# Pacing of the GpSimd queue's indirect scatters in the FFN phase: idle memsets in place of matmul-count waits

A Trainium2 kernel in raw Bass, reviewed for correctness before it was run.

## The reference

~~~python
import numpy as np
import jax
import jax.numpy as jnp
def _softmax(x, axis=-1):
    return jax.nn.softmax(x, axis=axis)
def _gelu(x):
    return jax.nn.gelu(x, approximate=True)
def _silu(x):
    return jax.nn.silu(x)
def _sigmoid(x):
    return jax.nn.sigmoid(x)
def _layernorm(x, axis=-1, eps=1e-05):
    m = jnp.mean(x, axis=axis, keepdims=True)
    v = jnp.var(x, axis=axis, keepdims=True)
    return (x - m) / jnp.sqrt(v + eps)
def _scatter_add(tgt, idx, src, axis=0):
    return tgt.at[idx].add(src)
def _segment_sum(src, seg, n):
    return jax.ops.segment_sum(src, seg, n)
kernel_name = 'mk_seq_preln_d1_jaxref_r8_f91847'
def setup_inputs(seed: int=0):
    np.random.seed(seed)
    _w = jnp.asarray
    def _L0_attn_setup():
        import jax, jax.numpy as jnp
        import numpy as np
        H = 8
        LN_EPS = 1e-05
        key = jax.random.key(seed)
        ks = jax.random.split(key, 4)
        B, S, D = (4, 256, 128)
        x = jax.random.normal(ks[0], (B, S, D), dtype=jnp.float32)
        sc = 1.0 / np.sqrt(D)
        Wq = jax.random.normal(ks[1], (D, D), dtype=jnp.float32) * sc
        Wk = jax.random.normal(ks[2], (D, D), dtype=jnp.float32) * sc
        Wv = jax.random.normal(ks[3], (D, D * H), dtype=jnp.float32) * sc
        return {'x': x, 'Wq': Wq, 'bq': jnp.zeros((D,), jnp.float32), 'Wk': Wk, 'bk': jnp.zeros((D,), jnp.float32), 'Wv': Wv, 'bv': jnp.zeros((D * H,), jnp.float32), 'gamma': jnp.ones((D,), jnp.float32), 'beta': jnp.zeros((D,), jnp.float32)}
    _L0_attn_in = _L0_attn_setup()
    def _L0_ffn_setup():
        import jax, jax.numpy as jnp
        import numpy as np
        E = 8
        TOP_K = 2
        D = 128
        DFF = 4 * D
        key = jax.random.key(seed)
        ks = jax.random.split(key, 6)
        b, s = (4, 128)
        x = jax.random.normal(ks[0], (b, s, D), dtype=jnp.float32)
        centroids = jax.random.normal(ks[1], (E, D), dtype=jnp.float32)
        W1 = jax.random.normal(ks[2], (E, D, DFF), dtype=jnp.float32) * (1.0 / np.sqrt(D))
        b1 = jax.random.normal(ks[3], (E, DFF), dtype=jnp.float32) * 0.01
        W2 = jax.random.normal(ks[4], (E, DFF, D), dtype=jnp.float32) * (1.0 / np.sqrt(DFF))
        b2 = jax.random.normal(ks[5], (E, D), dtype=jnp.float32) * 0.01
        return {'x': x, 'centroids': centroids, 'W1': W1, 'b1': b1, 'W2': W2, 'b2': b2}
    _L0_ffn_in = _L0_ffn_setup()
    _d = {'L0_attn_x': _L0_attn_in['x'], 'L0_attn_Wq': _L0_attn_in['Wq'], 'L0_attn_bq': _L0_attn_in['bq'], 'L0_attn_Wk': _L0_attn_in['Wk'], 'L0_attn_bk': _L0_attn_in['bk'], 'L0_attn_Wv': _L0_attn_in['Wv'], 'L0_attn_bv': _L0_attn_in['bv'], 'L0_attn_gamma': _L0_attn_in['gamma'], 'L0_attn_beta': _L0_attn_in['beta'], 'L0_ffn_centroids': _L0_ffn_in['centroids'], 'L0_ffn_W1': _L0_ffn_in['W1'], 'L0_ffn_b1': _L0_ffn_in['b1'], 'L0_ffn_W2': _L0_ffn_in['W2'], 'L0_ffn_b2': _L0_ffn_in['b2']}
    _x0 = _d['L0_attn_x']
    _d['L0_attn_x'] = jax.random.normal(jax.random.fold_in(jax.random.key(seed), 1), (32, 256, 128), dtype=_x0.dtype)
    del _x0
    return _d
def reference(L0_attn_x, L0_attn_Wq, L0_attn_bq, L0_attn_Wk, L0_attn_bk, L0_attn_Wv, L0_attn_bv, L0_attn_gamma, L0_attn_beta, L0_ffn_centroids, L0_ffn_W1, L0_ffn_b1, L0_ffn_W2, L0_ffn_b2):
    def _L0_attn_ref(x, Wq, bq, Wk, bk, Wv, bv, gamma, beta):
        import jax, jax.numpy as jnp
        import numpy as np
        H = 8
        LN_EPS = 1e-05
        B, S, D = x.shape
        dk = D // H
        mu = jnp.mean(x, axis=-1, keepdims=True)
        var = jnp.mean(jnp.square(x - mu), axis=-1, keepdims=True)
        xn = (x - mu) * jax.lax.rsqrt(var + LN_EPS) * gamma + beta
        q = (xn @ Wq + bq).reshape(B, S, H, dk).transpose(0, 2, 1, 3)
        k = (xn @ Wk + bk).reshape(B, S, H, dk).transpose(0, 2, 1, 3)
        v = (xn @ Wv + bv).reshape(B, S, H, D).transpose(0, 2, 1, 3)
        scores = jnp.einsum('bhsd,bhtd->bhst', q, k) / jnp.sqrt(jnp.asarray(dk, x.dtype))
        p = jax.nn.softmax(scores, axis=-1)
        att = jnp.einsum('bhst,bhtd->bhsd', p, v)
        out = att.reshape(S, B, D, H).sum(axis=-1).reshape(B, S, D)
        return out
    def _L0_ffn_ref(x, centroids, W1, b1, W2, b2):
        import jax, jax.numpy as jnp
        import numpy as np
        E = 8
        TOP_K = 2
        D = 128
        DFF = 4 * D
        b, s, d = x.shape
        u = x.reshape(b * s, d)
        n = u.shape[0]
        gates = jax.nn.sigmoid(u @ centroids.T)
        if TOP_K < E:
            topk_vals, topk_idx = jax.lax.top_k(gates, TOP_K)
            mask = jnp.zeros_like(gates).at[jnp.arange(n)[:, None], topk_idx].set(topk_vals)
            gates = mask / jnp.sum(mask, axis=-1, keepdims=True)
        h = jax.nn.gelu(jnp.einsum('nd,edf->enf', u, W1) + b1[:, None, :], approximate=False)
        outs = jnp.einsum('enf,efd->end', h, W2) + b2[:, None, :]
        out = jnp.einsum('ne,end->nd', gates, outs)
        return out.reshape(b, s, d)
    x = L0_attn_x
    x = x + _L0_attn_ref(_layernorm(x, axis=-1), L0_attn_Wq, L0_attn_bq, L0_attn_Wk, L0_attn_bk, L0_attn_Wv, L0_attn_bv, L0_attn_gamma, L0_attn_beta)
    x = x + _L0_ffn_ref(_layernorm(x, axis=-1), L0_ffn_centroids, L0_ffn_W1, L0_ffn_b1, L0_ffn_W2, L0_ffn_b2)
    return x
_drawn_inputs = setup_inputs
def setup_inputs(seed=0):
    import zlib
    import numpy as np
    out = dict(_drawn_inputs(seed))
    spreads = {'L0_attn_bq': (0.0, 0.1),
     'L0_attn_bk': (0.0, 0.8),
     'L0_attn_bv': (0.0, 0.1),
     'L0_attn_gamma': (1.0, 0.2),
     'L0_attn_beta': (0.0, 0.1)}
    factors = {'L0_ffn_b1': 8.0, 'L0_ffn_b2': 8.0}
    for name, (base, spread) in spreads.items():
        noise = np.random.default_rng([zlib.crc32(name.encode()), seed]).standard_normal(out[name].shape)
        drawn = base * np.exp(spread * noise) if base else spread * noise
        out[name] = jnp.asarray(drawn.astype(out[name].dtype))
    for name, factor in factors.items():
        out[name] = (out[name] * factor).astype(out[name].dtype)
    return out
~~~

## The kernel before

This version passed the check below.

Parts that the change does not touch are left out, as marked.

~~~python
from contextlib import ExitStack
import concourse.bass as bass
from concourse import mybir
ALU = mybir.AluOpType
ACT = mybir.ActivationFunctionType
AX = mybir.AxisListType
F32 = mybir.dt.float32
F32R = mybir.dt.float32r
BF16 = mybir.dt.bfloat16
I32 = mybir.dt.int32
U32 = mybir.dt.uint32
P = 128
B, S, D = 32, 256, 128
H = 8
DK = D // H
EPS = 1e-5
TILES = B * S // P
RING = 4
M_ROW = 96
E = 8
DFF = 4 * D
FC = DFF // P
TOP_K = 2
SLOTS = 512
ROWS = B * S
REGION = ROWS + SLOTS
FFN_TILES = (ROWS * TOP_K + E * (SLOTS - 1)) // SLOTS
EARLY_PAIRS = 11
EARLY_TILES = (EARLY_PAIRS * 512 * TOP_K - E * (SLOTS - 1)) // SLOTS
LATE_TILES = FFN_TILES - EARLY_TILES
FIRST_LATE = min(EARLY_TILES, 13)
WIDTH = D + 2
def build(nc, x_in, Wq, bq, Wk, bk, Wv, bv, gamma, beta, cent, W1, b1, W2, b2, out):
    with ExitStack() as ctx:
        def sb(name, shape, dt=F32):
            return ctx.enter_context(nc.sbuf_tensor(name, shape, dt))
        def sem(name):
            return ctx.enter_context(nc.semaphore(name))
# ... lines 39 to 103 left out
        expert_n = sb("expert_n", [P, E])
        region_i = sb("region_i", [P, E], I32)
        region = sb("region", [P, E])
        token_i = sb("token_i", [P, 4], I32)
        token = sb("token", [P, 4])
        total = sb("total", [P, E])
        tiles_i = sb("tiles_i", [P, 2, E], I32)
        tiles_f = sb("tiles_f", [P, E])
        tiles_end = sb("tiles_end", [P, E])
        ones_e = sb("ones_e", [P, E])
        done = sb("done", [P, E])
        base = sb("base", [P, E])
        tile_i = sb("tile_i", [P, FFN_TILES], I32)
        tile_n = sb("tile_n", [P, FFN_TILES])
        passed = sb("passed", [P, FFN_TILES, E])
        passed_end = sb("passed_end", [P, FFN_TILES, E])
        tile_e = sb("tile_e", [P, FFN_TILES])
        tile_start = sb("tile_start", [P, FFN_TILES])
        tile_k = sb("tile_k", [P, FFN_TILES])
        tile_row = sb("tile_row", [P, FFN_TILES])
        rest = sb("rest", [P, 512])
        table = sb("table", [P, FFN_TILES, 2], I32)
        pad_start = sb("pad_start", [P, E], I32)
        pad_rows = sb("pad_rows", [P, SLOTS // P, WIDTH])
        slots = nc.dram_tensor("slots", (E * REGION + SLOTS, WIDTH), F32).ap()
        comb = nc.dram_tensor("comb", (P, TILES, TOP_K, D), F32).ap()
        w_split = nc.dram_tensor("w_split", (E, P, 2, 2, DFF), F32).ap()
        w_lo = sb("w_lo", [P, 2, DFF], F32R)
        b_all = sb("b_all", [P, E, FC + 1])
        b_cur = [sb(f"b_cur{n}", [P, FC + 1]) for n in range(4)]
        gate_row = [sb(f"gate_row{n}", [P, SLOTS // P, 2]) for n in range(4)]
        ps_max = [ctx.enter_context(nc.psum_tensor(f"ps_max{n}", [P, 2, S], F32)) for n in range(2)]
        ps_st = [ctx.enter_context(nc.psum_tensor(f"ps_st{n}", [P, 2, S], F32)) for n in range(2)]
        ps_av = ctx.enter_context(nc.psum_tensor("ps_av", [P, 2, S], F32))
        ps_proj = ctx.enter_context(nc.psum_tensor("ps_proj", [P, 512], F32))
        ps_mv = ctx.enter_context(nc.psum_tensor("ps_mv", [P, 512], F32))
        ps_route = ctx.enter_context(nc.psum_tensor("ps_route", [P, 512], F32))
        norm_loaded, qk_loaded, v_loaded = sem("norm_loaded"), sem("qk_loaded"), sem("v_loaded")
        qk_ready, wv_ready = sem("qk_ready"), sem("wv_ready")
        const_ready, dve_const = sem("const_ready"), sem("dve_const")
        q_rest_ready, k_rest_ready = sem("q_rest_ready"), sem("k_rest_ready")
        v_rest_ready = sem("v_rest_ready")
        x_loaded = [sem(f"x_loaded{n}") for n in range(2)]
        bn_ready = sem("bn_ready")
        mv_ready = sem("mv_ready")
        var_ready = sem("var_ready")
        rstd_ready = sem("rstd_ready")
        shift_ready, shift2_ready = sem("shift_ready"), sem("shift2_ready")
        z_ready = sem("z_ready")
        zT_ready = sem("zT_ready")
        xnT_ready = sem("xnT_ready")
        q_proj, k_proj, v_proj = sem("q_proj"), sem("k_proj"), sem("v_proj")
        q_hi_ready, q_lo_ready = sem("q_hi_ready"), sem("q_lo_ready")
        k_hi_ready, k_lo_ready = sem("k_hi_ready"), sem("k_lo_ready")
        v_ready = sem("v_ready")
        stack_placed = [sem(f"stack_placed{n}") for n in range(RING)]
        m_placed = [sem(f"m_placed{n}") for n in range(RING)]
        smax_ready = sem("smax_ready")
        smax_reduced = sem("smax_reduced")
        maxT_ready = sem("maxT_ready")
        neg_maxT_ready = sem("neg_maxT_ready")
        st_ready = sem("st_ready")
        exp_done = sem("exp_done")
        av_done = sem("av_done")
        att_ready = sem("att_ready")
        rden_ready = sem("rden_ready")
        att_n_ready = sem("att_n_ready")
        x1_ready = sem("x1_ready")
        out_stored = sem("out_stored")
        b_loaded = sem("b_loaded")
        tabling, early_ready, late_ready = sem("tabling"), sem("early_ready"), sem("late_ready")
        padded = sem("padded")
        y_loaded = [sem(f"y_loaded{n}") for n in range(4)]
        w1_loaded = [sem(f"w1_loaded{n}") for n in range(2)]
        w2_loaded = [sem(f"w2_loaded{n}") for n in range(2)]
        raw1_loaded, raw2_loaded = sem("raw1_loaded"), sem("raw2_loaded")
        w1_hi_ready, w1_lo_ready, w1_saved = sem("w1_hi_ready"), sem("w1_lo_ready"), sem("w1_saved")
        w2_hi_ready, w2_lo_ready, w2_saved = sem("w2_hi_ready"), sem("w2_lo_ready"), sem("w2_saved")
        comb_loaded = [sem(f"comb_loaded{n}") for n in range(4)]
        pair_summed, summed = sem("pair_summed"), sem("summed")
        b_placed = [sem(f"b_placed{n}") for n in range(4)]
        yT2_psum, y_hi_ready, y_lo_ready = sem("yT2_psum"), sem("y_hi_ready"), sem("y_lo_ready")
        h_psum, h_f32_ready, h_hi_ready, h_lo_ready = sem("h_psum"), sem("h_f32_ready"), sem("h_hi_ready"), sem("h_lo_ready")
        o_psum, oT_ready, o_tok_psum, res_ready = sem("o_psum"), sem("oT_ready"), sem("o_tok_psum"), sem("res_ready")
        added = [sem(f"added{n}") for n in range(4)]
        gate_row_ready = sem("gate_row_ready")
        paused = sem("paused")
        cent_loaded = sem("cent_loaded")
        centT_psum, centT_ready = sem("centT_psum"), sem("centT_ready")
        iota_ready = sem("iota_ready")
        floats_ready = sem("floats_ready")
        route_const = sem("route_const")
        bn2_ready, mv2_ready = sem("bn2_ready"), sem("mv2_ready")
        var2_ready, rstd2_ready = sem("var2_ready"), sem("rstd2_ready")
        y_ready, y_copied = sem("y_ready"), sem("y_copied")
        yT_psum, yT_ready = sem("yT_psum"), sem("yT_ready")
        logits_ready, expn_ready = sem("logits_ready"), sem("expn_ready")
        gating = sem("gating")
        picked_ready = sem("picked_ready")
        rank_ready = sem("rank_ready")
        filled, slots_known = sem("filled"), sem("slots_known")
        scattered = [[sem(f"scattered{n}_{k}") for k in range(TOP_K)] for n in range(2)]
        GATING = 11
        def wait(eng, s, value):
            if not isinstance(value, int) or value > 0:
                eng.wait_ge(s, value)
        class Period:
            def __init__(self, i, r):
                self.i, self.r, self.fixed = i, r, isinstance(i, int)
                self.odd = r % 2 == 1
            def batch(self, lag):
                o = self.r - lag
                b = self.i * 4 + o
                if self.fixed and not 0 <= b < B:
                    return None
                return b, self.i + o // 4, o % 4
            def pair(self, lead):
                o = self.r + lead
                assert o % 2 == 0
                n = self.i * 2 + o // 2
                if self.fixed and not 0 <= n < B // 2:
                    return None
                return n, (o // 2) % 2
            def expert(self, lag):
                e = self.i - lag
                return None if self.fixed and not 0 <= e < E else e
        def same_parity(t, lead):
            return t.i + (t.r + lead) // 4
        def periods(eng, body, end=35):
            for j in range(-4, 12):
                body(Period(j // 4, j % 4))
            with eng.Fori(3, 6) as i:
                for r in range(4):
                    body(Period(i, r))
            for j in range(24, end):
                body(Period(j // 4, j % 4))
        def ps_k(t, n):
            return ps_mv[:] if t.fixed and n == 0 else ps_proj[:]
        def cols(t, first, count):
            pattern = "p h t s -> p (h t s)" if len(t.shape) == 4 else "p h s -> p (h s)"
            return t[:].rearrange(pattern)[:, first * 512:(first + count) * 512]
        w_raw = Wv_raw[:].rearrange("p (w f) -> p w f", w=2)
        w_hi = bv_raw[:].bitcast(F32R).rearrange("p (w f) -> p w f", w=2)
        h_f32 = [cols(probs[1], n, 1) for n in range(2)]
        oT = [cols(probs[1], 2 + n, 1) for n in range(2)]
        res = [cols(probs[1], 4 + n, 1) for n in range(4)]
        rows = SLOTS // P * WIDTH
        y_tile = [probs[b][:].rearrange("p h t s -> p (h t s)")[:, c:c + rows].rearrange("p (c w) -> p c w", w=WIDTH)
                  for b, c in ((0, 0), (0, rows), (0, 2 * rows), (0, 3 * rows))]
        w1_buf = [cols(q_stack[0], 2 * n, 2) for n in range(2)]
        w2_buf = [cols(q_stack[1], 2 * n, 2) for n in range(2)]
        w1_hi, w1_lo = [w[:, 0:DFF] for w in w1_buf], [w[:, DFF:] for w in w1_buf]
        w2_hi, w2_lo = [w[:, 0:DFF] for w in w2_buf], [w[:, DFF:] for w in w2_buf]
        pairs = [probs[n // 2][:].rearrange("p h t s -> p (h t s)")[:, n % 2 * 2048:n % 2 * 2048 + 2048].rearrange(
            "p (c k d) -> p c k d", c=8, k=TOP_K) for n in range(4)]
        y_hi = [cols(q_stack[2], n, 1) for n in range(2)]
        y_lo = [cols(q_stack[2], 2 + n, 1) for n in range(2)]
        h_hi = [[cols(k_stack[n], f, 1) for f in range(FC)] for n in range(2)]
        h_lo = [[cols(k_stack[2 + n], f, 1) for f in range(FC)] for n in range(2)]
        ps_h = [ps_st[n][:].rearrange("p a s -> p (a s)") for n in range(2)] + [ps_mv[:], ps_av[:].rearrange("p a s -> p (a s)")]
        ps_o = [ps_max[n][:].rearrange("p a s -> p (a s)") for n in range(2)]
        ps_y = ps_proj[:]
        ps_t = ps_route[:]
        class Step:
            def __init__(self, i, r):
                self.i, self.r, self.fixed = i, r, isinstance(i, int)
                step = 4 * i + r if self.fixed else FFN_TILES
                self.first, self.start = step == -1, step == 0
                self.early = self.round(35 + step, 35)
                self.drain = self.round(34 + step, 35)
                self.last = self.round(34, 34) if step in (-1, 0) else None
            def round(self, j, first):
                return Period(j // 4, j % 4) if first <= j <= 40 else None
            def tile(self, lead):
                o = self.r + lead
                n = self.i * 4 + o
                if self.fixed and not 0 <= n < FFN_TILES:
                    return None
                return n, self.i + o // 4, o % 4
        def steps(eng, body):
            last = (FFN_TILES - 3) // 4
            for t in range(-2, 12):
                body(Step(t // 4, t % 4))
            with eng.Fori(3, last) as i:
                for r in range(4):
                    body(Step(i, r))
            for t in range(4 * last, FFN_TILES + 2):
                body(Step(t // 4, t % 4))
        def since(n, back):
# ... lines 293 to 299 left out
        def _(sp):
# ... lines 301 to 323 left out
            def load_w1(n, r):
                e = expert_of(n)
                if since(n, 2):
                    sp.wait_ge(h_psum, 4 * (n - 1))
                sp.dma_start(w1_buf[r % 2].bitcast(F32), split_of(e, 0)).then_inc(w1_loaded[r % 2], 16)
            def load_y(n, i, r):
# ... lines 330 to 380 left out
                if t.r == 0 and t.expert(0) is not None:
                    if t.fixed and t.i == 0:
                        sp.wait_ge(wv_ready, 2)
                    wait(sp, w1_lo_ready, t.i)
                    sp.dma_start(w_raw[:, 0, :], W1[bass.ds(t.i, 1)].rearrange("e d f -> d (e f)")).then_inc(raw1_loaded, 16)
                if t.r == 1 and t.expert(1) is not None:
                    wait(sp, w2_lo_ready, t.i)
                    save_split(t.i - 1, 1, w2_saved)
                if t.r == 2 and t.expert(0) is not None:
                    wait(sp, w2_lo_ready, t.i)
                    sp.dma_start(w_raw[:, 1, :], W2[bass.ds(t.i, 1)].rearrange("e (p f) d -> p (e f d)", p=P)).then_inc(raw2_loaded, 16)
                if t.r == 3 and t.expert(0) is not None:
                    wait(sp, w1_lo_ready, t.i + 1)
                    save_split(t.i, 0, w1_saved)
            sp.dma_start(b_all[:, :, 0:FC], b1.rearrange("e (p f) -> p e f", p=P),
                         allow_slow_non_contiguous=True).then_inc(b_loaded, 16)
            sp.dma_start(b_all[:, :, FC:FC + 1], b2.rearrange("e (p o) -> p e o", o=1),
                         allow_slow_non_contiguous=True).then_inc(b_loaded, 16)
            periods(sp, body)
            sp.wait_ge(early_ready, 1)
            sp.wait_ge(w1_saved, 32 * E)
            sp.wait_ge(st_ready, 8 * 29)
            load_w1(0, 0)
            def load(t):
                step = t.i * 4 + t.r
                if t.tile(2):
                    load_y(*t.tile(2))
                if t.tile(1):
                    n, i, r = t.tile(1)
                    e = expert_of(n)
                    if since(n, 4):
                        sp.wait_ge(oT_ready, n - 3)
                    elif not since(n, 1):
                        sp.wait_ge(b_loaded, 32)
                    sp.dma_start(b_cur[r][:], b_all[:, bass.ds(e, 1), :].rearrange("p a b -> p (a b)")).then_inc(b_placed[r], 16)
                if t.tile(2) and since(t.tile(2)[0], 1):
                    load_w1(t.tile(2)[0], t.r + 2)
                if t.tile(1):
                    if since(n, 2):
                        sp.wait_ge(o_psum, n - 1)
                    elif not since(n, 1):
                        sp.wait_ge(w2_saved, 32 * E)
                        sp.wait_ge(st_ready, 8 * 30)
                    sp.dma_start(w2_buf[r % 2].bitcast(F32), split_of(e, 1)).then_inc(w2_loaded[r % 2], 16)
                if t.fixed and 7 <= step <= 10:
                    if step == 7:
                        sp.wait_ge(late_ready, 1)
                    for e in range(2 * step - 14, 2 * step - 12):
                        pad(e)
            steps(sp, load)
            for r in range(4):
                sp.wait_ge(added[r], 64 * ((FFN_TILES - r + 3) // 4))
            for q in range(8):
                if q >= 4:
                    sp.wait_ge(summed, q - 3)
                sp.dma_start(pairs[q % 4], comb[:, 8 * q:8 * q + 8, :, :]).then_inc(comb_loaded[q % 4], 16)
            sp.wait_ge(out_stored, 16 * 8)
        @block.gpsimd
        def _(pool):
            pool.memset(minus_half[:], -0.5).then_inc(const_ready, 1)
            pool.memset(ident[:], 0.0).then_inc(const_ready, 1)
            pool.wait_ge(const_ready, 2)
            pool.affine_select(out=ident[:], in_=ident[:], compare_op=ALU.not_equal, fill=1.0, base=0,
                               pattern=[[-1, P]], channel_multiplier=1).then_inc(const_ready, 1)
            def set_stack(n):
                pool.memset(k_stack[n][:].bitcast(F32), 1.0).then_inc(k_rest_ready, 1)
            def set_v_and_route():
                for n in range(2):
                    pool.memset(v_aug[n][:], 1.0).then_inc(v_rest_ready, 1)
                pool.iota(expert_i[:], pattern=[[1, E]], base=0, channel_multiplier=0).then_inc(iota_ready, 1)
                pool.iota(region_i[:], pattern=[[REGION, E]], base=0, channel_multiplier=0).then_inc(iota_ready, 1)
                pool.iota(token_i[:], pattern=[[TOP_K, 4]], base=0, channel_multiplier=TOP_K * TILES).then_inc(iota_ready, 1)
                pool.iota(tile_i[:], pattern=[[1, FFN_TILES]], base=0, channel_multiplier=0).then_inc(iota_ready, 1)
                pool.memset(ones_bf[:], 1.0).then_inc(route_const, 1)
                pool.memset(ones_e[:], 1.0).then_inc(route_const, 1)
                pool.memset(picked[:], 0.0).then_inc(route_const, 1)
                pool.memset(pad_rows[:], 0.0).then_inc(route_const, 1)
                pool.wait_ge(route_const, 4)
                pool.affine_select(out=before[:], in_=ones_bf[:], compare_op=ALU.is_gt, fill=0.0, base=0,
                                   pattern=[[1, P]], channel_multiplier=-1).then_inc(route_const, 1)
                pool.memset(pad_rows[:, :, D + 1].bitcast(I32), 2 * TOP_K * ROWS).then_inc(route_const, 1)
            def by_part(w, which):
                return w[:, which, :].rearrange("p (f u) -> p f u", f=FC)
            def raw_by_part(which):
                pattern = "p (u f) -> p f u" if which == 0 else "p (f u) -> p f u"
                return w_raw[:, which, :].rearrange(pattern, f=FC)
            pauses = [0]
            def pause():
                wait(pool, paused, pauses[0])
                pauses[0] += 1
                pool.memset(rest[:], 0.0).then_inc(paused, 1)
            def split_hi(which):
                ones = ones_e[:, 0:1].unsqueeze(2).to_broadcast([P, FC, P])
                return pool.tensor_tensor(by_part(w_hi, which), raw_by_part(which), ones, ALU.mult)
            def split_lo(which):
                return pool.tensor_tensor(by_part(w_lo, which), raw_by_part(which), by_part(w_hi, which).bitcast(F32), ALU.subtract)
            def body(t):
                ln1 = None if t.odd else t.pair(4)
                ln2 = t.pair(-5) if t.odd else None
                if ln1:
                    wait(pool, var_ready, ln1[0] + 1)
                    wait(pool, z_ready, ln1[0])
                    pool.tensor_tensor(rstd[:], var_e[:], minus_half[:], ALU.pow).then_inc(rstd_ready, 1)
                    wait(pool, rstd_ready, ln1[0] + 1)
                    pool.tensor_tensor(shift[:], neg_mean[:], rstd[:], ALU.mult).then_inc(shift_ready, 1)
                k, pr = (0, t.pair(-9)) if t.odd else (1, t.pair(-10))
                nb = t.batch(3)
                step = 4 * t.i + t.r - 35 if t.fixed else -1
                def scatter(first, last):
                    if not pr:
                        return
                    n, par_s = pr
                    if first == 0:
                        known = n + 1 if t.fixed else pool.to_reg(n + 1)
                        groups = 0 if not nb else 2 * nb[0] + 2 if t.fixed else pool.to_reg(2 * nb[0] + 2)
                        pool.wait_ge(const_ready, 3)
                        pool.wait_ge(slots_known, known)
                        if nb:
                            pool.wait_ge(av_done, groups)
                    for c in range(first, last):
                        pool.indirect_dma_start(slots, bass.IndirectOffsetOnAxis(slot_idx[par_s][:, k, c:c + 1], 0),
                                                y_row[par_s][k][:, c, :], None).then_inc(scattered[par_s][k], 16)
                        if step >= 1 and c % 2 == 1:
                            pause()
                scatter(0, 4)
                if nb:
                    b, bi, slot = nb
                    par = slot % 2
                    wait(pool, rden_ready, b + 1)
                    pool.tensor_tensor(att_n[par][:], att[par][:, :, :, 0:DK],
                                       rden[par][:].unsqueeze(3).to_broadcast([P, 2, 8, DK]),
                                       ALU.mult).then_inc(att_n_ready, 1)
                if nb:
                    wait(pool, att_n_ready, b + 1)
                    xs = X1[:, bass.ds(b * 2, 2), :]
                    pool.tensor_tensor(xs, xs, att_n[par][:].rearrange("p g m d -> p g (m d)"),
                                       ALU.add).then_inc(x1_ready, 1)
                if ln2:
                    wait(pool, var2_ready, ln2[0] + 1)
                    wait(pool, y_ready, ln2[0])
                    pool.tensor_tensor(rstd2[:], var2[:], minus_half[:], ALU.pow).then_inc(rstd2_ready, 1)
                if ln2:
                    wait(pool, rstd2_ready, ln2[0] + 1)
                    pool.tensor_tensor(shift2[:], neg_mean2[:], rstd2[:], ALU.mult).then_inc(shift2_ready, 1)
                if t.r == 1 and t.expert(0) is not None:
                    wait(pool, w1_saved, 32 * t.i)
                    wait(pool, raw1_loaded, 16 * (t.i + 1))
                    split_hi(0).then_inc(w1_hi_ready, 1)
                if t.r == 2 and t.expert(0) is not None:
                    wait(pool, w1_hi_ready, t.i + 1)
                    split_lo(0).then_inc(w1_lo_ready, 1)
                if t.r == 3 and t.expert(0) is not None:
                    wait(pool, w2_saved, 32 * t.i)
                    wait(pool, raw2_loaded, 16 * (t.i + 1))
                    split_hi(1).then_inc(w2_hi_ready, 1)
                if t.r == 0 and t.expert(1) is not None:
                    wait(pool, w2_hi_ready, t.i)
                    split_lo(1).then_inc(w2_lo_ready, 1)
                if t.fixed and t.i == -1:
                    if t.r == 0:
                        for n in range(RING):
                            set_stack(n)
                    if t.r == RING - 1:
                        set_v_and_route()
            periods(pool, body)
            comb_rows = comb.rearrange("p c k d -> (p c k) d")
            last_row = pool.to_reg(TOP_K * ROWS - 1)
            def combine(t):
                if t.early:
                    body(t.early)
                if t.tile(-2):
                    n, i, r = t.tile(-2)
                    done_tiles = n + 1 if t.fixed else pool.to_reg(n + 1)
                    pool.wait_ge(const_ready, 3)
                    pool.wait_ge(res_ready, done_tiles)
                    pool.wait_ge(gate_row_ready, done_tiles)
                    for c in range(SLOTS // P):
                        if not t.early and c > 0 and not (t.fixed and n + 3 >= FFN_TILES):
                            products = 4 * (n + 3) + c if t.fixed else pool.to_reg(4 * (n + 3) + c)
                            pool.wait_ge(const_ready, 3)
                            pool.wait_ge(h_psum, products)
                        pool.indirect_dma_start(
                            comb_rows, bass.IndirectOffsetOnAxis(gate_row[r][:, c, 1:2].bitcast(I32), 0),
                            res[r][:, c * P:(c + 1) * P], None, bounds_check=last_row,
                            oob_is_err=False).then_inc(added[r], 16)
                        if t.early and c % 2 == 1:
                            pause()
            steps(pool, combine)
        @block.scalar
        def _(act):
            act.wait_ge(centT_psum, 1)
            act.activation(centT[:], ps_route[:, 0:E], ACT.Copy).then_inc(centT_ready, 1)
            def arrange_weights():
                act.wait_ge(qk_loaded, 4 * 16)
                act.activation(Wq_p[:].rearrange("p (d h) -> p d h", h=H),
                               Wq_raw[:].rearrange("p (h d) -> p d h", h=H), ACT.Copy).then_inc(qk_ready, 1)
                act.activation(Wk_p[:].rearrange("p (d h) -> p d h", h=H),
                               Wk_raw[:].rearrange("p (h d) -> p d h", h=H), ACT.Copy).then_inc(qk_ready, 1)
                act.wait_ge(norm_loaded, 2 * 16)
            def exps(t, h):
                nb = t.batch(2)
                if nb:
                    b, bi, slot = nb
                    if h == 0:
                        wait(act, av_done, 2 * b - 2)
                    wait(act, st_ready, 8 * b + h + 1)
                    act.activation(probs[slot % 2][:, h, :, :], ps_st[h % 2][:], ACT.Exp,
                                   scale=DK ** -0.5).then_inc(exp_done, 1)
            def body(t, units=range(H)):
                prep = t.pair(3) if t.odd else None
                prep_k = None if t.odd else t.pair(2)
                ry = None if t.odd else t.pair(-6)
                rl = t.pair(-7) if t.odd else None
                for h in units:
                    exps(t, h)
                    if h in (0, 1) and prep:
                        n = prep[0]
                        if h == 0:
                            wait(act, shift_ready, n + 1)
                            wait(act, zT_ready, n)
                        for c in range(2 * h, 2 * h + 2):
                            last = act.activation(z[:, c, :], tile_of(n, c), ACT.Identity, bias=shift[:, c:c + 1],
                                                  scale=rstd[:, c:c + 1])
                        if h == 1:
                            last.then_inc(z_ready, 1)
                            if t.fixed and n == 0:
                                arrange_weights()
                    if h in (1, 2) and ry:
                        ny, py = ry
                        if h == 1:
                            wait(act, shift2_ready, ny + 1)
                            if not (t.fixed and ny < 2):
                                act.wait_ge(scattered[py][0], 64 * same_parity(t, -6))
                        for c in range(2 * h - 2, 2 * h):
                            last = act.activation(y_row[py][0][:, c, 0:D], tile_of(ny, c), ACT.Identity,
                                                  bias=shift2[:, c:c + 1], scale=rstd2[:, c:c + 1])
                        if h == 2:
                            last.then_inc(y_ready, 1)
                    if h == 1 and rl:
                        wait(act, logits_ready, rl[0] + 1)
                        wait(act, gating, GATING * rl[0])
                        act.activation(expn[:], ps_route[:, 0:4 * E].rearrange("p (c e) -> p c e", e=E), ACT.Exp,
                                       scale=-1.0).then_inc(expn_ready, 1)
                    if h == 1 and t.batch(1):
                        b, bi, slot = t.batch(1)
                        wait(act, maxT_ready, b + 1)
                        if not (t.fixed and b < 2):
                            o = slot - 2
                            act.wait_ge(m_placed[o % 4], 16 * (bi + o // 4 + 1))
                        act.activation(neg_maxT[slot % 2][:], ps_mv[0:H, 0:S], ACT.Copy, scale=-1.0).then_inc(neg_maxT_ready, 1)
                    if h == 2 and t.batch(1):
                        b, bi, slot = t.batch(1)
                        wait(act, neg_maxT_ready, b + 1)
                        act.wait_ge(stack_placed[slot], 96 * (bi + 1))
                        act.dma_start(q_stack[slot][M_ROW:M_ROW + 1, :, :].rearrange("p h s -> p (h s)").bitcast(F32),
                                      neg_maxT[slot % 2][:].bitcast(F32)).then_inc(m_placed[slot], 16)
                    if h == 2 and prep_k:
                        n, par = prep_k
                        wait(act, k_proj, n + 1)
                        act.activation(k_hi[par][:], ps_k(t, n), ACT.Identity, bias=bk_c[:, 0:1]).then_inc(k_hi_ready, 1)
                    if h == 3 and prep:
                        n, par = prep
                        wait(act, zT_ready, n + 1)
                        wait(act, v_proj, n - 1)
                        act.activation(xnT[par][:], ps_proj[:], ACT.Identity, bias=beta_c[:, 0:1],
                                       scale=gamma_c[:, 0:1]).then_inc(xnT_ready, 1)
                    if h == 5 and prep:
                        n, par = prep
                        wait(act, q_proj, n + 1)
                        if not (t.fixed and n < 2):
                            for o in (t.r + 3 - 4, t.r + 3 - 3):
                                act.wait_ge(stack_placed[o % 4], 96 * (t.i + o // 4 + 1))
# ... lines 653 to 664 left out
            def hidden(t, f):
                if t.tile(0):
                    n, i, r = t.tile(0)
                    par = r % 2
                    if f == 0:
                        act.wait_ge(b_placed[r], loads(i, r, 4))
                    act.wait_ge(h_psum, 4 * n + f + 1)
                    if not (t.fixed and 4 * n + f < 2):
                        act.wait_ge(h_lo_ready, 4 * n + f - 1)
# ... lines 674 to 677 left out
            def body_b(t):
# ... lines 679 to 681 left out
                if t.tile(1):
                    n, i, r = t.tile(1)
# ... lines 684 to 700 left out
        def _(pe):
            pe.wait_ge(const_ready, 3)
            def warm_up(count):
                for _ in range(count):
# ... lines 705 to 860 left out
            def body_b(t):
                for f in range(FC):
                    part = slice(f * P, (f + 1) * P)
                    if t.tile(0):
                        n, i, r = t.tile(0)
# ... lines 866 to 873 left out
                        three(ps_h[f], w1_hi[par][:, part], w1_lo[par][:, part], y_hi[par], y_lo[par],
                              True, True).then_inc(h_psum, 1)
                    if t.tile(-1):
                        n, i, r = t.tile(-1)
# ... lines 878 to 895 left out
                    if f == 1 and t.tile(-2):
                        n, i, r = t.tile(-2)
# ... lines 898 to 909 left out
                    if f == 0 and t.tile(1):
                        n, i, r = t.tile(1)
# ... lines 912 to 919 left out
        def _(dve):
# ... lines 921 to 1181 left out
            def hidden_lo(t, f):
                if t.tile(0):
                    n, i, r = t.tile(0)
                    dve.wait_ge(h_hi_ready, 4 * n + f + 1)
                    lo_part(h_lo[r % 2][f], h_f32[f % 2], h_hi[r % 2][f], h_lo_ready)
            def body_b(t):
                if t.drain:
                    body(t.drain, range(1, 2))
                if t.tile(-2):
                    n, i, r = t.tile(-2)
# ... lines 1192 to 1196 left out
                if t.tile(1):
                    n, i, r = t.tile(1)
# ... lines 1199 to 1203 left out
                if t.tile(-2):
                    n, i, r = t.tile(-2)
# ... lines 1206 to 1213 left out
                if t.drain:
                    body(t.drain, range(5, 8))
                if t.early:
                    body(t.early, range(1))
                if t.tile(-1):
                    n, i, r = t.tile(-1)
# ... lines 1220 to 1235 left out
_INS = ['L0_attn_x', 'L0_attn_Wq', 'L0_attn_bq', 'L0_attn_Wk', 'L0_attn_bk', 'L0_attn_Wv', 'L0_attn_bv', 'L0_attn_gamma', 'L0_attn_beta',
        'L0_ffn_centroids', 'L0_ffn_W1', 'L0_ffn_b1', 'L0_ffn_W2', 'L0_ffn_b2']
def kernel(**inputs):
# ... lines 1239 to 1244 left out
    for name in _INS:
        a = _np.ascontiguousarray(inputs[name])
        arrays[f"in_{name}_dram"] = a
        args.append(nc.dram_tensor(f"in_{name}_dram", a.shape, _mybir.dt.from_np(a.dtype), kind="ExternalInput").ap())
    args.append(nc.dram_tensor("out_0_dram", (B, S, D), F32, kind="ExternalOutput").ap())
# ... lines 1250 to 1253 left out
~~~

## The change

The GpSimd queue issues the indirect DMAs that scatter gated expert results into `comb`, and these should be spread out rather than issued in a burst. Outside the early steps the spacing came from waits on `h_psum`, with register arithmetic inside the dynamic loop. The new version uses one method everywhere: after every second scatter the engine clears the scratch tensor `rest`, which takes up time. Because nothing reads `rest`, the `paused` semaphore and its build-time counter are dropped, and the same `pause()` can also run inside `Fori`.

~~~diff
--- before.py
+++ after.py
@@ -186,9 +186,8 @@
         h_psum, h_f32_ready, h_hi_ready, h_lo_ready = sem("h_psum"), sem("h_f32_ready"), sem("h_hi_ready"), sem("h_lo_ready")
         o_psum, oT_ready, o_tok_psum, res_ready = sem("o_psum"), sem("oT_ready"), sem("o_tok_psum"), sem("res_ready")
         added = [sem(f"added{n}") for n in range(4)]
         gate_row_ready = sem("gate_row_ready")
-        paused = sem("paused")
         cent_loaded = sem("cent_loaded")
         centT_psum, centT_ready = sem("centT_psum"), sem("centT_ready")
         iota_ready = sem("iota_ready")
         floats_ready = sem("floats_ready")
@@ -463,13 +462,10 @@
                 return w[:, which, :].rearrange("p (f u) -> p f u", f=FC)
             def raw_by_part(which):
                 pattern = "p (u f) -> p f u" if which == 0 else "p (f u) -> p f u"
                 return w_raw[:, which, :].rearrange(pattern, f=FC)
-            pauses = [0]
             def pause():
-                wait(pool, paused, pauses[0])
-                pauses[0] += 1
-                pool.memset(rest[:], 0.0).then_inc(paused, 1)
+                pool.memset(rest[:], 0.0)
             def split_hi(which):
                 ones = ones_e[:, 0:1].unsqueeze(2).to_broadcast([P, FC, P])
                 return pool.tensor_tensor(by_part(w_hi, which), raw_by_part(which), ones, ALU.mult)
             def split_lo(which):
@@ -554,17 +550,13 @@
                     pool.wait_ge(const_ready, 3)
                     pool.wait_ge(res_ready, done_tiles)
                     pool.wait_ge(gate_row_ready, done_tiles)
                     for c in range(SLOTS // P):
-                        if not t.early and c > 0 and not (t.fixed and n + 3 >= FFN_TILES):
-                            products = 4 * (n + 3) + c if t.fixed else pool.to_reg(4 * (n + 3) + c)
-                            pool.wait_ge(const_ready, 3)
-                            pool.wait_ge(h_psum, products)
                         pool.indirect_dma_start(
                             comb_rows, bass.IndirectOffsetOnAxis(gate_row[r][:, c, 1:2].bitcast(I32), 0),
                             res[r][:, c * P:(c + 1) * P], None, bounds_check=last_row,
                             oob_is_err=False).then_inc(added[r], 16)
-                        if t.early and c % 2 == 1:
+                        if c % 2 == 1:
                             pause()
             steps(pool, combine)
         @block.scalar
         def _(act):
~~~

## The check

The check is the build for the chip, then a run in the instruction-level simulator with its race detector on. The run must end, and the outputs must be finite and agree with the reference within bounds. The ways it can end:

A. it passes
B. a data race: two accesses to the same memory (SBUF, PSUM or DRAM) that nothing orders, a PSUM bank conflict among them
C. a semaphore race: a wait that different increments can meet, or an increment or clear that is not ordered with a wait and can change what the wait sees
D. deadlock or hang: instructions wait on each other for ever, whether the build finds the cycle, the simulator stops, or the run times out
E. NaN or inf turns up in an output or on the way
F. wrong values: finite, but they differ from the reference by more than the check allows
G. a read of memory that was never written or still holds another tile's data, or an access out of bounds
H. the build refuses the kernel: no space, an operand or instruction that the hardware rules do not allow, or a check of the builder such as low-precision accumulation
I. the chip stops the program with an error

## The review, before the run

**`rest` (least trust).** In the lines shown, its only accessor is `pool.memset(rest[:], 0.0)`, and every call writes the whole [128, 512] tensor. Before, `wait(pool, paused, pauses[0])` made each memset wait for the one before it, which is exactly a write-after-write edge. Now the memset neither waits nor increments.

The first close pair comes at step 1. `combine` runs `body(t.early)` for period 36, so `step` is 1. `t.r` is 0, so `pair(-10)` gives n = 13, and `scatter(0, 4)` runs. It pauses after c = 1 and after c = 3. Only the indirect DMAs for c = 2 and c = 3 lie between, and `scatter` waits only when `first == 0`. No wait separates the two writes of the same bytes.

The count grows from 18 pauses to 88:
- Scatters give 10: steps 1 to 5, two each.
- `combine` gives 78: 39 tiles, two each, where only tiles 0 to 3 paused before.

Later waits on `res_ready` or `gate_row_ready` do not close the gap. No memset signals anything, and between c = 1 and c = 3 of one tile there is no wait at all.

On silicon the order looks harmless. Each Q7 core handles its own 16 partitions of every instruction in sequence, and every write is zero. The check, however, asks whether something orders the accesses. The Trainium skill's GPSIMD page says completion of a Pool instruction does not hold back the next one and that consecutive Pool instructions are no barrier between cores. The code agrees in style: `pool.wait_ge(route_const, 4)` stands between the two overlapping writes of `pad_rows`. The removed wait had no other evident use than this ordering. The open question is whether the detector credits same-engine program order for write after write.

**Removed `h_psum` waits.** They asked for 4(n+3)+c products before chunk c of tile n, for n = 4 to 35. The data dependencies remain in `pool.wait_ge(res_ready, done_tiles)` and `pool.wait_ge(gate_row_ready, done_tiles)`. Tiles 0 to 3 and 36 to 38 already ran without the pacing wait. Safe as far as shown.

**`res[r]`, `gate_row[r]`, `added[r]`.** Each tile still issues four DMAs of 16, so 64 per tile. SP's final wait `64 * ((FFN_TILES - r + 3) // 4)` still matches: 640 for r = 0, 1, 2 and 576 for r = 3. Buffers have depth four. The refill waits are in lines left out, but the change does not touch them. Tile n+4 cannot add to `added[r]` before its `res_ready`, so no new ambiguity is visible.

**`paused`.** The semaphore, its counter and both uses are gone together, and the lines shown hold no other reference. Every other semaphore keeps its counts.

**`comb`.** Destination rows come from the routing and padding goes past `bounds_check=last_row`. The final loads follow all `added` waits. Unchanged.

**Deadlock.** Waits were only removed, and every increment that another engine awaits is kept. `pause()` inside `Fori` no longer needs a running count, so the loop body is valid for every trip.

**Build.** The fp32 memset of an SBUF tensor on GpSimd is the same instruction as before. Unsignalled instructions already exist, such as the first three `act.activation(z[:, c, :], ...)`. Removing a semaphore only relieves pressure.

**Numerics and uninitialised reads.** Values in `rest` reach nothing in the lines shown. The scatters read the same `res` and index columns. No result changes.

So one suspicion stays open: unsignalled overlapping writes of `rest` on GpSimd. The earlier author spent a dedicated semaphore on precisely that edge, which tilts the forecast toward a race report. A detector that trusts in-order writes within one engine would let this pass.

A 0.40, B 0.53, C 0.02, D 0.02, E 0.00, F 0.01, G 0.01, H 0.01, I 0.00

Forecast: B

## The result

The version failed with a data race.

~~~text
RaceCondition: Single-core race (core 0)
WRITE(rest) without proper synchronization with prior op WRITE(rest) which is Pool instruction #295, but this WRITE is only synchronized with Pool instructions through #291.
Prior Instruction I-2464 :  PL Memset out=[dt.float32@rest_set:[[512, 128], [1, 512]]] mode=Const constant=0 
Current Instruction I-2471 :  PL Memset out=[dt.float32@rest_set:[[512, 128], [1, 512]]] mode=Const constant=0 
~~~

## The repair

A later version passed the same check. Against the failing version:

~~~diff
--- before.py
+++ after.py
@@ -181,18 +181,19 @@
         w2_hi_ready, w2_lo_ready, w2_saved = sem("w2_hi_ready"), sem("w2_lo_ready"), sem("w2_saved")
         comb_loaded = [sem(f"comb_loaded{n}") for n in range(4)]
         pair_summed, summed = sem("pair_summed"), sem("summed")
         b_placed = [sem(f"b_placed{n}") for n in range(4)]
         yT2_psum, y_hi_ready, y_lo_ready = sem("yT2_psum"), sem("y_hi_ready"), sem("y_lo_ready")
         h_psum, h_f32_ready, h_hi_ready, h_lo_ready = sem("h_psum"), sem("h_f32_ready"), sem("h_hi_ready"), sem("h_lo_ready")
         o_psum, oT_ready, o_tok_psum, res_ready = sem("o_psum"), sem("oT_ready"), sem("o_tok_psum"), sem("res_ready")
         added = [sem(f"added{n}") for n in range(4)]
         gate_row_ready = sem("gate_row_ready")
+        paused = sem("paused")
         cent_loaded = sem("cent_loaded")
         centT_psum, centT_ready = sem("centT_psum"), sem("centT_ready")
         iota_ready = sem("iota_ready")
         floats_ready = sem("floats_ready")
         route_const = sem("route_const")
         bn2_ready, mv2_ready = sem("bn2_ready"), sem("mv2_ready")
         var2_ready, rstd2_ready = sem("var2_ready"), sem("rstd2_ready")
         y_ready, y_copied = sem("y_ready"), sem("y_copied")
         yT_psum, yT_ready = sem("yT_psum"), sem("yT_ready")
@@ -457,20 +458,28 @@
                 pool.wait_ge(route_const, 4)
                 pool.affine_select(out=before[:], in_=ones_bf[:], compare_op=ALU.is_gt, fill=0.0, base=0,
                                    pattern=[[1, P]], channel_multiplier=-1).then_inc(route_const, 1)
                 pool.memset(pad_rows[:, :, D + 1].bitcast(I32), 2 * TOP_K * ROWS).then_inc(route_const, 1)
             def by_part(w, which):
                 return w[:, which, :].rearrange("p (f u) -> p f u", f=FC)
             def raw_by_part(which):
                 pattern = "p (u f) -> p f u" if which == 0 else "p (f u) -> p f u"
                 return w_raw[:, which, :].rearrange(pattern, f=FC)
+            pauses = [0]
             def pause():
-                pool.memset(rest[:], 0.0)
+                wait(pool, paused, pauses[0])
+                pauses[0] += 1
+                pool.memset(rest[:], 0.0).then_inc(paused, 1)
+            steady = [0]
+            def pause_at(count):
+                pool.wait_ge(paused, count if isinstance(count, int) else pool.to_reg(count))
+                pool.wait_ge(const_ready, 3)
+                pool.memset(rest[:], 0.0).then_inc(paused, 1)
             def split_hi(which):
                 ones = ones_e[:, 0:1].unsqueeze(2).to_broadcast([P, FC, P])
                 return pool.tensor_tensor(by_part(w_hi, which), raw_by_part(which), ones, ALU.mult)
             def split_lo(which):
                 return pool.tensor_tensor(by_part(w_lo, which), raw_by_part(which), by_part(w_hi, which).bitcast(F32), ALU.subtract)
             def body(t):
                 ln1 = None if t.odd else t.pair(4)
                 ln2 = t.pair(-5) if t.odd else None
                 if ln1:
@@ -550,19 +559,23 @@
                     pool.wait_ge(const_ready, 3)
                     pool.wait_ge(res_ready, done_tiles)
                     pool.wait_ge(gate_row_ready, done_tiles)
                     for c in range(SLOTS // P):
                         pool.indirect_dma_start(
                             comb_rows, bass.IndirectOffsetOnAxis(gate_row[r][:, c, 1:2].bitcast(I32), 0),
                             res[r][:, c * P:(c + 1) * P], None, bounds_check=last_row,
                             oob_is_err=False).then_inc(added[r], 16)
                         if c % 2 == 1:
-                            pause()
+                            if t.early:
+                                pause()
+                                steady[0] = pauses[0] - 2 * (n + 1) if c == 3 else None
+                            else:
+                                pause_at(2 * n + steady[0] + c // 2)
             steps(pool, combine)
         @block.scalar
         def _(act):
             act.wait_ge(centT_psum, 1)
             act.activation(centT[:], ps_route[:, 0:E], ACT.Copy).then_inc(centT_ready, 1)
             def arrange_weights():
                 act.wait_ge(qk_loaded, 4 * 16)
                 act.activation(Wq_p[:].rearrange("p (d h) -> p d h", h=H),
                                Wq_raw[:].rearrange("p (h d) -> p d h", h=H), ACT.Copy).then_inc(qk_ready, 1)
~~~

## Which parts matter

Each of these was run through the same check:

- only the part of the repair at lines 190 to 190 (from `cent_loaded = sem("cent_loaded")`) of the failing version: failed with a data race, as before
- the repair without its part at lines 559 to 559 (from `pause()`) of the failing version: failed with a data race, as before

## Why

**The fault.** The change drops the three parts of `pause()` that ordered one memset after the one before: `wait(pool, paused, pauses[0])`, `pauses[0] += 1`, and `.then_inc(paused, 1)` on the memset. What remains is `pool.memset(rest[:], 0.0)`, which signals nothing and waits for nothing. Every call writes the same full [128, 512] tensor, so each call overlaps the one before it.

The GpSimd block is printed whole, and `pause()` is its only memset of `rest`. Both Pool memsets in the tool's message are therefore calls of `pause()`.

The earliest pair by program order is in step 1. There `combine` runs `body(t.early)` for period 36. `step` is 4 * 9 + 0 - 35 = 1, and `pair(-10)` gives n = 13, so `scatter(0, 4)` runs and pauses after c = 1 and after c = 3. Only the indirect DMAs for c = 2 and c = 3 lie between, and the waits of `scatter` stand under `if first == 0`. At the second memset, Pool has gained no knowledge that the first completed.

That is the form of the message: the write is "only synchronized with Pool instructions through #291", while the prior write is #295. The detector did not accept program order on Pool as ordering between these two writes. The message does not name the step, so the match with step 1 is a deduction from program order.

**The repair.** It has three linked pieces.

- `paused = sem("paused")` brings the semaphore back. On its own it failed with a data race, since nothing used it.
- `pause()` again waits for all earlier memsets and increments `paused`.
- In `combine`, `pause()` stays for early tiles only, and other tiles use `pause_at(2 * n + steady[0] + c // 2)`.

The third piece is needed, because the repair without it still raced. A Python counter does not advance per trip of `Fori`. Steps -2 to 11 make 10 scatter pauses and 20 for tiles 0 to 9, which is 30. The loop body is then traced once, with waits of 30 to 37. On its second trip 38 memsets have already been issued, so a wait for 30 no longer covers the previous one. After six trips 78 have been issued, while the build-time counter stands at 38. That run's message is not printed, so this arithmetic is its likely cause rather than a quoted one.

`pause_at` takes its count from the tile number `n`, which inside `Fori` is computed from the loop variable. After tile 3, `pauses[0]` is 18 and `steady[0]` is 18 - 8 = 10. Tile 4 then waits for 18 and 19, and tile 38 ends with 87, one below the total of 88. Each wait equals the number of earlier memsets, so it requires all of them to be complete.

This is a real completion edge, so it cures the missing order and does not merely hide it from the checker.

**What has nothing to do with it.** The removed `h_psum` waits are not restored, and the repaired version passes. The `pool.wait_ge(const_ready, 3)` in `pause_at` orders none of the memsets: the printed increments bring `const_ready` to 3 at the start of the Pool block. Whether it serves another purpose is not settled; a version without it was not run.

## On a chip

Probably only the checker objects. The Trainium skill's GPSIMD page says each core serves its own 16 partitions of every instruction and starts the next when its share is finished, so two full-tensor memsets of the same zero should leave the same bytes in either case. No printed line reads `rest`, but parts of the kernel are left out and no chip run is shown.

## The review in hindsight

The review forecast B and named the right tensor, the right engine and the earliest pair. The deciding step was "No wait separates the two writes of the same bytes", together with the remark that the removed wait "had no other evident use than this ordering". Its count of 18 pauses growing to 88 agrees with the counts in the repair.

It left 0.40 on a pass because it could not tell whether the detector accepts program order within one engine. The result settles that: it does not for these memsets. The `route_const` wait that the review cited between the two writes of `pad_rows` pointed the same way.

One point was left undeveloped. Under deadlock it noted that `pause()` inside `Fori` "no longer needs a running count". That is true for hanging, but ordering the memsets inside the loop by a counted wait on `paused` does need a count that follows the trips, as the failed partial repair suggests.

## What to carry to other kernels

A scratch tensor that nobody reads still needs its writes ordered: this checker reported two overlapping Pool writes where no semaphore wait covered the first. Before deleting a semaphore that only one engine both raises and awaits, find the pair of accesses it separates. When such a counted wait goes into a runtime loop, derive the count from the loop variable, and check it against the number of increments before the loop, per trip and after it.
